# Routed-expert block loop: pair-weight selection moved from the Scalar to the Vector engine, with narrower records, an earlier record prefetch and new slot-reuse waits

A Trainium2 kernel in raw Bass, reviewed for correctness before it was run.

## The reference

~~~python
import numpy as np
import jax
import jax.numpy as jnp
def _softmax(x, axis=-1):
    return jax.nn.softmax(x, axis=axis)
def _gelu(x):
    return jax.nn.gelu(x, approximate=True)
def _silu(x):
    return jax.nn.silu(x)
def _sigmoid(x):
    return jax.nn.sigmoid(x)
def _layernorm(x, axis=-1, eps=1e-05):
    m = jnp.mean(x, axis=axis, keepdims=True)
    v = jnp.var(x, axis=axis, keepdims=True)
    return (x - m) / jnp.sqrt(v + eps)
def _scatter_add(tgt, idx, src, axis=0):
    return tgt.at[idx].add(src)
def _segment_sum(src, seg, n):
    return jax.ops.segment_sum(src, seg, n)
kernel_name = 'mk_adaln_d1_jaxref_r8_2445a7'
def setup_inputs(seed: int=0):
    np.random.seed(seed)
    _w = jnp.asarray
    def _L0_attn_setup():
        import jax, jax.numpy as jnp
        import numpy as np
        EPS = 1e-15
        HEAD_DIM = 32
        PAD_VAL = 1.0
        key = jax.random.key(seed)
        k1, k2, k3, k4 = jax.random.split(key, 4)
        B, N, C = (2, 512, 256)
        s = 1.0 / np.sqrt(C).astype(np.float32)
        x = jax.random.normal(k1, (B, N, C), jnp.float32)
        w_qkv = jax.random.normal(k2, (3 * C, C), jnp.float32) * s
        w_proj = jax.random.normal(k3, (C, C), jnp.float32) * s
        b_proj = jax.random.normal(k4, (C,), jnp.float32) * 0.01
        return {'x': x, 'w_qkv': w_qkv, 'w_proj': w_proj, 'b_proj': b_proj}
    _L0_attn_in = _L0_attn_setup()
    def _L0_ffn_setup():
        import jax, jax.numpy as jnp
        import numpy as np
        H = 256
        M = 176
        E = 32
        TOPK = 6
        G = 8
        TOPK_G = 4
        SH = 2
        B, S = (1, 128)
        key = jax.random.key(seed)
        ks = jax.random.split(key, 9)
        sc = 0.02
        return {'x': jax.random.normal(ks[0], (B, S, H), dtype=jnp.float32), 'w_router': jax.random.normal(ks[1], (H, E), dtype=jnp.float32) * sc, 'corr_bias': jax.random.normal(ks[2], (E,), dtype=jnp.float32) * 0.1, 'gate_w': jax.random.normal(ks[3], (E, H, M), dtype=jnp.float32) * sc, 'up_w': jax.random.normal(ks[4], (E, H, M), dtype=jnp.float32) * sc, 'down_w': jax.random.normal(ks[5], (E, M, H), dtype=jnp.float32) * sc, 'sh_gate_w': jax.random.normal(ks[6], (H, M * SH), dtype=jnp.float32) * sc, 'sh_up_w': jax.random.normal(ks[7], (H, M * SH), dtype=jnp.float32) * sc, 'sh_down_w': jax.random.normal(ks[8], (M * SH, H), dtype=jnp.float32) * sc}
    _L0_ffn_in = _L0_ffn_setup()
    _L0_c = _w((lambda *s: np.random.randn(*s).astype(np.float32) * 0.05)(2, 256))
    _L0_wmod = _w((lambda *s: np.random.randn(*s).astype(np.float32) * 0.05)(256, 6 * 256) * 256 ** (-0.5))
    _d = {'L0_attn_x': _L0_attn_in['x'], 'L0_attn_w_qkv': _L0_attn_in['w_qkv'], 'L0_attn_w_proj': _L0_attn_in['w_proj'], 'L0_attn_b_proj': _L0_attn_in['b_proj'], 'L0_ffn_w_router': _L0_ffn_in['w_router'], 'L0_ffn_corr_bias': _L0_ffn_in['corr_bias'], 'L0_ffn_gate_w': _L0_ffn_in['gate_w'], 'L0_ffn_up_w': _L0_ffn_in['up_w'], 'L0_ffn_down_w': _L0_ffn_in['down_w'], 'L0_ffn_sh_gate_w': _L0_ffn_in['sh_gate_w'], 'L0_ffn_sh_up_w': _L0_ffn_in['sh_up_w'], 'L0_ffn_sh_down_w': _L0_ffn_in['sh_down_w'], 'L0_c': _L0_c, 'L0_wmod': _L0_wmod}
    _x0 = _d['L0_attn_x']
    _d['L0_attn_x'] = jax.random.normal(jax.random.fold_in(jax.random.key(seed), 1), (2, 1024, 256), dtype=_x0.dtype)
    del _x0
    return _d
def reference(L0_attn_x, L0_attn_w_qkv, L0_attn_w_proj, L0_attn_b_proj, L0_ffn_w_router, L0_ffn_corr_bias, L0_ffn_gate_w, L0_ffn_up_w, L0_ffn_down_w, L0_ffn_sh_gate_w, L0_ffn_sh_up_w, L0_ffn_sh_down_w, L0_c, L0_wmod):
    def _L0_attn_ref(x, w_qkv, w_proj, b_proj):
        import jax, jax.numpy as jnp
        import numpy as np
        EPS = 1e-15
        HEAD_DIM = 32
        PAD_VAL = 1.0
        B, N, C = x.shape
        d = HEAD_DIM
        h = C // d
        qkv = (x @ w_qkv.T).reshape(B, N, 3, C)
        q, k, v = (qkv[:, :, 0], qkv[:, :, 1], qkv[:, :, 2])
        def to_heads(t):
            return t.reshape(B, N, h, d).transpose(0, 2, 3, 1)
        q = jax.nn.relu(to_heads(q))
        k = jax.nn.relu(to_heads(k))
        v = to_heads(v)
        v_pad = jnp.pad(v, ((0, 0), (0, 0), (0, 1), (0, 0)), constant_values=PAD_VAL)
        vk = jnp.einsum('bhen,bhdn->bhed', v_pad, k)
        out = jnp.einsum('bhed,bhdn->bhen', vk, q)
        out = out[:, :, :-1] / (out[:, :, -1:] + EPS)
        out = out.reshape(B, C, N).transpose(0, 2, 1)
        return out @ w_proj.T + b_proj
    def _L0_ffn_ref(x, w_router, corr_bias, gate_w, up_w, down_w, sh_gate_w, sh_up_w, sh_down_w):
        import jax, jax.numpy as jnp
        import numpy as np
        H = 256
        M = 176
        E = 32
        TOPK = 6
        G = 8
        TOPK_G = 4
        SH = 2
        B, S = (1, 128)
        b, s, h = x.shape
        xf = x.reshape(-1, h)
        T = xf.shape[0]
        logits = xf @ w_router
        scores = jax.nn.sigmoid(logits)
        sfc = scores + corr_bias
        grp = sfc.reshape(T, G, E // G)
        top2, _ = jax.lax.top_k(grp, 2)
        group_scores = top2.sum(-1)
        _, gidx = jax.lax.top_k(group_scores, TOPK_G)
        group_mask = jax.nn.one_hot(gidx, G, dtype=jnp.float32).sum(axis=1) > 0
        score_mask = jnp.repeat(group_mask, E // G, axis=1)
        masked = jnp.where(score_mask, sfc, -jnp.inf)
        _, topk_idx = jax.lax.top_k(masked, TOPK)
        topk_w = jnp.take_along_axis(scores, topk_idx, axis=1)
        combine = jnp.zeros((T, E), dtype=x.dtype).at[jnp.arange(T)[:, None], topk_idx].add(topk_w)
        g = jnp.einsum('th,ehm->etm', xf, gate_w)
        u = jnp.einsum('th,ehm->etm', xf, up_w)
        eo = jnp.einsum('etm,emh->eth', jax.nn.silu(g) * u, down_w)
        routed = jnp.einsum('te,eth->th', combine, eo)
        shared = jax.nn.silu(xf @ sh_gate_w) * (xf @ sh_up_w) @ sh_down_w
        return (routed + shared).reshape(b, s, h)
    x = L0_attn_x
    mod = (_silu(L0_c) @ L0_wmod).reshape(L0_c.shape[0], 6, 1, -1)
    sa, ca, ga, sb, cb, gb = (mod[:, 0], mod[:, 1], mod[:, 2], mod[:, 3], mod[:, 4], mod[:, 5])
    ga = (2 * (ga >= 0) - 1) * jnp.maximum(jnp.abs(ga), 0.25)
    gb = (2 * (gb >= 0) - 1) * jnp.maximum(jnp.abs(gb), 0.25)
    h = _layernorm(x, axis=-1) * (1 + ca) + sa
    x = x + ga * _L0_attn_ref(h, L0_attn_w_qkv, L0_attn_w_proj, L0_attn_b_proj)
    h = _layernorm(x, axis=-1) * (1 + cb) + sb
    x = x + gb * _L0_ffn_ref(h, L0_ffn_w_router, L0_ffn_corr_bias, L0_ffn_gate_w, L0_ffn_up_w, L0_ffn_down_w, L0_ffn_sh_gate_w, L0_ffn_sh_up_w, L0_ffn_sh_down_w)
    return x
_drawn_inputs = setup_inputs
def setup_inputs(seed=0):
    import zlib
    import numpy as np
    out = dict(_drawn_inputs(seed))
    spreads = {}
    factors = {'L0_attn_w_qkv': 4.927,
     'L0_attn_w_proj': 4.499,
     'L0_attn_b_proj': 8.0,
     'L0_ffn_w_router': 8.0,
     'L0_ffn_corr_bias': 8.0,
     'L0_ffn_gate_w': 8.0,
     'L0_ffn_up_w': 8.0,
     'L0_ffn_down_w': 8.0,
     'L0_ffn_sh_gate_w': 8.0,
     'L0_ffn_sh_up_w': 8.0,
     'L0_ffn_sh_down_w': 8.0,
     'L0_c': 3.778,
     'L0_wmod': 3.798}
    for name, (base, spread) in spreads.items():
        noise = np.random.default_rng([zlib.crc32(name.encode()), seed]).standard_normal(out[name].shape)
        drawn = base * np.exp(spread * noise) if base else spread * noise
        out[name] = jnp.asarray(drawn.astype(out[name].dtype))
    for name, factor in factors.items():
        out[name] = (out[name] * factor).astype(out[name].dtype)
    return out
~~~

## The kernel before

This version passed the check below.

Parts that the change does not touch are left out, as marked.

~~~python
def build_block(nc, x_in, w_qkv, w_proj, b_proj, w_router, corr_bias, gate_w, up_w, down_w,
                sh_gate_w, sh_up_w, sh_down_w, cond, w_mod, out):
    import concourse.bass as bass
    from concourse import mybir
    from contextlib import ExitStack
    f32, i32, u32, bf16 = mybir.dt.float32, mybir.dt.int32, mybir.dt.uint32, mybir.dt.bfloat16
    ALU, ACT, AX = mybir.AluOpType, mybir.ActivationFunctionType, mybir.AxisListType
    P = 128
    B, N, C = x_in.shape
    T = B * N
    NT = T // P
    TB = NT // B
    GT = 4
    NG = TB // GT
    W = GT * P
    KC = C // P
    HD = 32
    NH = C // HD
    HH = NH // KC
    VE = HD + 1
    E, _, M = gate_w.shape
    M2 = 2 * M
    KD = M // 2
    SM = sh_gate_w.shape[1]
    SC = [(a, min(P, SM - a)) for a in range(0, SM, P)]
    TOPK, G, TOPG = 6, 8, 4
    EG = E // G
    NBLK = (T * TOPK - E) // P + E + 1
    TURNS = -(-NBLK // 4)
    FEWEST = T * TOPK // P // 4 - 1
    MAP_W = P + 8
    XW = C + 2 * E
    PAIR_ROWS = T * E
    LN_EPS, DIV_EPS, GUARD = 1e-5, 1e-15, 0.25
    LOW = -1.5e38
    x_v = x_in.rearrange("b (p i) c -> p b i c", p=P)
    out_v = out.rearrange("b (p i) c -> p b i c", p=P)
    ctx = ExitStack()
    with ctx:
        def sb(name, shape, dt=f32):
            return ctx.enter_context(nc.sbuf_tensor(name, shape, dt))
        def sem(name):
            return ctx.enter_context(nc.semaphore(name))
        def shared_part(region, width):
            at = [0]
            def take(n):
                a = at[0]
                at[0] += n
                assert at[0] <= width, (at[0], width)
                return region[:, a:a + n]
            return take
        pair_rows = nc.dram_tensor("pair_rows", (PAIR_ROWS, XW), f32).ap()
        gb_dram = nc.dram_tensor("gate_rows", (1, B * C), f32).ap()
        x1_dram = nc.dram_tensor("x1_rows", (T, C), f32).ap()
        token_sums = [nc.dram_tensor(f"token_sums{a}", (T, C), f32).ap() for a in range(2)]
        x1_tiles = x1_dram.rearrange("(b p i) c -> p b i c", b=B, p=P)
        sums_v = [a.rearrange("(b p i) c -> p b i c", b=B, p=P) for a in token_sums]
        EARLY = 24
        gate_up = sb("gate_up", [P, E * KC * M2])
        gu_v = gate_up[:, :].rearrange("p (e k m) -> p e k m", e=E, k=KC)
        down = sb("down", [P, 2 * E * C])
        dn_v = down[:, :].rearrange("p (m f) -> p m f", m=2)
        XH = sb("XH", [P, NT, XW])
        X = XH[:, :, 0:C]
        score_cols = XH[:, :, C:C + E]
        tok_buf = sb("tok_buf", [P, NT * C])
        xn = tok_buf[:, :].rearrange("p (i c) -> p i c", i=NT)
        h2T = tok_buf[:, :].rearrange("p (b k n) -> p b k n", b=B, k=KC)
        sh_gu = sb("sh_gu", [P, 2, KC, SM])
        sh_dn = sb("sh_dn", [P, len(SC), C])
        router = sb("router", [P, KC, E])
        sT = sb("sT", [P, len(SC), W])
        sh_rows = sb("sh_rows", [P, 2, C])
        zeros = sh_rows[:, :, :].rearrange("p s c -> p (s c)")[:, 0:XW]
        bad_rows = sb("bad_rows", [P, P])[:, :]
        dest = sb("dest", [P, 4], i32)
        rows_i = sb("rows_i", [P, NT, TOPK], i32)
        ident = sb("ident", [P, P])
        iota_e = sb("iota_e", [P, E])
        iota_p = sb("iota_p", [P, 1])
        sigmoid_table = sb("sigmoid_table", [P, 1])
        used = sb("used", [P, E])
        rstd = sb("rstd", [P, NT])
        rstd2 = sb("rstd2", [P, NT])
        minus_half = sb("minus_half", [P, TB])
        modT = sb("modT", [P, 4, B])
        mapf = sb("mapf", [P, 5])
        block = sb("block", [P, 3])
        part = shared_part(down, 2 * E * C)
        wmod_sb = part(KC * 6 * C).rearrange("p (k n) -> p k n", k=KC)
        csT = part(KC * B).rearrange("p (k b) -> p k b", k=KC)
        csB = part(KC * B * P).rearrange("p (k b n) -> p k b n", k=KC, b=B)
        wqkv_raw = part(3 * KC * C).rearrange("p (o c) -> p o c", o=3 * KC)
# ... lines 94 to 123 left out
        mv = part(NT * 2).rearrange("p (i k) -> p i k", i=NT)
        mv2 = part(NT * 2).rearrange("p (i k) -> p i k", i=NT)
        before = part(TB * E).rearrange("p (e i) -> p e i", i=TB)
        pair = part(4 * TB * G).rearrange("p (a m h) -> p a m h", a=2, h=2)
        gs = part(TB * G).rearrange("p (i g) -> p i g", i=TB)
        gmask = part(TB * G).rearrange("p (i g) -> p i g", i=TB)
        top = part(TB * 8).rearrange("p (i k) -> p i k", i=TB)
        top_f = part(TB * 8).rearrange("p (i k) -> p i k", i=TB)
        top_i = part(TB * 8).bitcast(u32).rearrange("p (i k) -> p i k", i=TB)
        part = shared_part(tok_buf, NT * C // 2)
        R = 4
        xg = part(R * C).rearrange("p (s c) -> p s c", s=R)
        xT = part(2 * C).rearrange("p (s k n) -> p s k n", s=2, k=KC)
        aT = part(2 * 2 * P).rearrange("p (s m n) -> p s m n", s=2, m=2)
        part = shared_part(tok_buf[:, NT * C // 2:], NT * C // 2)
        yw = part(R * C).rearrange("p (s c) -> p s c", s=R)
        act_g = part(2 * M).rearrange("p (s m) -> p s m", s=2)
        act = part(2 * M).rearrange("p (s m) -> p s m", s=2)
        rec = part(R * (XW - C)).rearrange("p (s w) -> p s w", s=R)
        pair_weight = part(R)
        map_i = down[96:97, 0:2 * MAP_W + 1].bitcast(i32)
        assert KD <= 96
        gb_again = gate_up[:, 2 * NT * C:2 * NT * C + B * C].rearrange("p (b c) -> p b c", b=B)
        sums = gate_up[:, 0:2 * NT * C].rearrange("p (a i c) -> p a i c", a=2, i=NT)
        banks = [ctx.enter_context(nc.psum_tensor(f"bank{i}", [P, 512], f32)) for i in range(8)]
        filled = [sem(f"bank{i}_filled") for i in range(8)]
        drained = [sem(f"bank{i}_drained") for i in range(8)]
        ld_c, ld_mod, ld_qkv, ld_proj, ld_route, ld_sh = (sem("ld_" + n) for n in ("c", "mod", "qkv", "proj", "route", "shared"))
        ld_mod_rows = sem("ld_mod_rows")
        ld_x = [sem(f"ld_x{i}") for i in range(NT // GT)]
        ld_early, ld_late = sem("ld_early_weights"), sem("ld_late_weights")
        consts, ident_ready = sem("constants_ready"), sem("identity_ready")
        pool_passed = sem("pool_passed_waits")
        dve_own, pool_own = sem("dve_own_steps"), sem("pool_own_steps")
        var_ready, rstd_ready, xn_ready, xb_ready = (sem(n) for n in ("var_ready", "rstd_ready", "xn_ready", "xb_ready"))
        cs_ready, wpT_ready, kv_used = (
            sem(n) for n in ("csB_ready", "gated_projection_ready", "keys_values_used"))
        var2_ready, rstd2_ready, h2_ready = (sem(n) for n in ("var2_ready", "rstd2_ready", "h2_ready"))
        x1_stored = [sem(f"x1_stored{g}") for g in range(NT // GT)]
        x1_back = sem("x1_back")
        sel_ready, recs_ready, dispatched = (sem(n) for n in ("chosen_ready", "rows_ready", "rows_dispatched"))
        zeros_ready, sums_clear, heads_clear = sem("zeros_ready"), sem("token_sums_clear"), sem("segment_heads_clear")
        dest_ready = sem("destinations_ready")
        sh_stored = [sem(f"shared_rows_stored{s}") for s in range(2)]
        mapf_ready = sem("map_columns_ready")
        gb_ready, gb_stored, gb_back = sem("gate_rows_ready"), sem("gate_rows_stored"), sem("gate_rows_back")
        rec_loaded = [sem(f"block_records_loaded{s}") for s in range(R)]
        x_loaded = [sem(f"block_rows_loaded{s}") for s in range(R)]
        weight_ready = sem("pair_weight_ready")
        scattered = [sem(f"scattered{s}") for s in range(R)]
        x_turned, xT_copied, gu_done, silu_done, act_done, act_turned, aT_copied, y_done, y_scaled = (
            sem(n) for n in ("x_turned", "xT_copied", "gate_up_done", "silu_done", "act_done", "act_turned", "aT_copied", "y_done", "y_scaled"))
        OT = 2
        POOL_ADDS = (1, 3, 5, 6)
# ... lines 178 to 285 left out
        def await_read(eng, key):
            eng.wait_ge(free(key), use[key][1])
        def wait(eng, s, value):
            if not isinstance(value, int) or value > 0:
                eng.wait_ge(s, value)
        def first(n):
            return isinstance(n, int) and n == 0
        def load_last_turn(eng):
            return 1 + eng.value_load(map_i[0:1, 2 * MAP_W:2 * MAP_W + 1], min_val=FEWEST - 1, max_val=TURNS - 2)
        def load_values(eng, which, section, turn, first):
            _, values = nc.values_load_multi_w_load_instructions(
                map_i[0:1, bass.ds(section * MAP_W + 1 + first + R * turn, 2 * R)], engines=(which,),
# ... lines 298 to 315 left out
        def _(sp):
# ... lines 317 to 334 left out
            sp.dma_start(token_sums[1].rearrange("(p n) c -> p n c", p=P),
                         zeros[:, 0:C].unsqueeze(1).broadcast_to([P, NT, C])).then_inc(sums_clear, 16)
            def load_gate_up(e0, e1, s):
                for a, w in enumerate((gate_w, up_w)):
# ... lines 339 to 341 left out
            for e in range(0, EARLY, 8):
                load_gate_up(e, e + 8, ld_early)
            sp.dma_start(pair_rows.rearrange("(r e) w -> r e w", e=E)[0:P],
                         zeros[:, :].unsqueeze(1).broadcast_to([P, E, XW])).then_inc(heads_clear, 16)
            sp.wait_ge(gb_ready, B)
            sp.dma_start(gb_dram, gate_rows[0:1, :]).then_inc(gb_stored, 16)
            for b in range(B):
                for g in range(NG):
                    for i in range(GT - 2, GT):
                        await_read(sp, ("proj", b, g * GT + i))
                    t = b * TB + g * GT
                    sp.dma_start(x1_tiles[:, b, g * GT:(g + 1) * GT, :], X[:, t:t + GT, :]).then_inc(x1_stored[t // GT], 16)
            sp.wait_ge(h2_ready, NT)
            sp.wait_ge(gb_stored, 16)
            for m in range(2):
                sp.dma_start(dn_v[0:KD, m, :].rearrange("p (e c) -> p e c", e=E),
                             down_w[:, m * KD:(m + 1) * KD, :].rearrange("e p c -> p e c")).then_inc(ld_late, 16)
            SP = mybir.EngineType.SP
            sp.wait_ge(recs_ready, 2 * B)
            sp.wait_ge(mapf_ready, 1)
            load_gate_up(EARLY, E, ld_late)
            await_read(sp, ("map",))
            sp.wait_ge(dispatched, 16 * NT * TOPK)
            def load_rows(c, col):
                sp.dma_start(xg[:, c, :], pair_rows[bass.DynSlice(col, P, E), 0:C]).then_inc(x_loaded[c], 16)
            def load_records(c, col):
                sp.dma_start(rec[:, c, :], pair_rows[bass.DynSlice(col, P, E), C:XW]).then_inc(rec_loaded[c], 16)
            cols = load_values(sp, SP, 1, 0, 0)
            for c in range(R):
                load_rows(c, cols[c])
            def step(turn, last):
                cols = load_values(sp, SP, 1, turn, 0)
                for c in range(R):
                    if not last:
                        sp.wait_ge(x_turned, R * turn + c + 1)
                        load_rows(c, cols[c + R])
                    wait(sp, scattered[c], 16 * turn)
                    load_records(c, cols[c])
                if isinstance(turn, int) and turn == 0:
                    for g in range(NT // GT):
                        t = g * GT
                        sp.dma_start(X[:, t:t + GT, :], x1_tiles[:, t // TB, t % TB:t % TB + GT, :]).then_inc(x1_back, 16)
            last_turn = blocks(sp, step)
            def fetch_sums(a, g):
                t = g * OT
                sp.dma_start(sums[:, a, t:t + OT, :], sums_v[a][:, t // TB, t % TB:t % TB + OT, :]).then_inc(fetched[g], 16)
            early = 2
            for a in range(2):
                for s in range(a, R, 2):
                    sp.wait_ge(scattered[s], 16 * last_turn + 16)
                for g in range(early):
                    fetch_sums(a, g)
                if a == 0:
                    sp.dma_start(gb_again.rearrange("p b c -> p (b c)"), gb_dram.partition_broadcast(P)).then_inc(gb_back, 16)
            for g in range(early, NT // OT):
                for a in range(2):
# ... lines 398 to 404 left out
        def _(pool):
# ... lines 406 to 410 left out
            nc.gpsimd.memset(sh_rows[:, :, :], 0.0).then_inc(zeros_ready, 1)
            link(nc.gpsimd.memset(ident[:, :], 0.0))
            nc.gpsimd.affine_select(out=ident[:, :], in_=ident[:, :], compare_op=ALU.not_equal, fill=1.0,
                                    base=0, pattern=[[-1, P]], channel_multiplier=1).then_inc(ident_ready, 1)
# ... lines 415 to 426 left out
            nc.gpsimd.iota(iota_e[:, :], [[1, E]], base=0, channel_multiplier=0,
                           allow_small_or_imprecise_dtypes=True).then_inc(consts, 1)
            nc.gpsimd.iota(iota_p[:, :], [[1, 1]], base=0, channel_multiplier=1,
                           allow_small_or_imprecise_dtypes=True).then_inc(consts, 1)
            nc.gpsimd.memset(vv[:, :, :, HD:VE], 1.0).then_inc(consts, 1)
            link(nc.gpsimd.memset(XH[:, :, C + E:XW], 0.0))
# ... lines 433 to 437 left out
            nc.gpsimd.iota(iota_n[:, :], [[P, NT]], base=0, channel_multiplier=0,
                           allow_small_or_imprecise_dtypes=True).then_inc(consts, 1)
            nc.gpsimd.memset(nd, 0.0).then_inc(consts, 1)
            link(nc.gpsimd.memset(later[:, :, :], 1.0))
# ... lines 442 to 452 left out
            def dispatch(a, z):
                for n in range(a, z):
                    t, k = n // TOPK, n % TOPK
                    pool.wait_ge(recs_ready, t // GT + 1)
                    nc.gpsimd.indirect_dma_start(
                        out=pair_rows, out_offset=bass.IndirectOffsetOnAxis(ap=rows_i[:, t, k:k + 1], axis=0),
                        in_=XH[:, t, :], in_offset=None).then_inc(dispatched, 16)
            second_deviation(0, 0)
            second_deviation(0, 1)
# ... lines 462 to 470 left out
            def scatter(c, n, turns):
                pool.wait_ge(y_scaled, n + 1)
                pool.wait_ge(dest_ready, n + 1)
                wait(pool, scattered[(c - 2) % R], 16 * turns)
                pool.sem_inc(pool_passed, 1)
                nc.gpsimd.indirect_dma_start(
                    out=token_sums[c % 2], out_offset=bass.IndirectOffsetOnAxis(ap=dest[:, c:c + 1], axis=0),
                    in_=yw[:, c, :], in_offset=None, bounds_check=T - 1, oob_is_err=False,
                    compute_op=ALU.add).then_inc(scattered[c], 16)
            def step(turn, last):
                for c in range(R):
# ... lines 482 to 492 left out
        def _(act_e):
# ... lines 494 to 496 left out
            for g in range(2 * KC):
                key = ("wT", g)
                ps = await_result(act_e, key)
                n = 3 * C // 2
                nc.scalar.activation(wT[:, g // 2, (g % 2) * n:(g % 2 + 1) * n], ps[:, 0:n], ACT.Copy).then_inc(free(key), 1)
            def tokens(b, g):
                for k in range(KC):
# ... lines 504 to 519 left out
            def tile(b, i):
# ... lines 521 to 531 left out
                nc.scalar.activation(vv[:, t % 2, :, 0:HD], ps[:, C:2 * C].rearrange("p (h e) -> p h e", h=NH),
                                     ACT.Copy).then_inc(free(key), 1)
            def tiles(b, g):
                for i in range(g * GT, (g + 1) * GT):
                    tile(b, i)
            def attend(b):
                for i in range(TB):
# ... lines 539 to 542 left out
                    nc.scalar.activation(oT[:, i % 2], ps[:, 0:C].rearrange("p (k n) -> p k n", k=KC),
                                         ACT.Copy).then_inc(free(key), 1)
                    if b == 0:
                        beside(i + 1)
# ... lines 547 to 555 left out
            def turned(b, g):
                for k in range(KC):
                    key = ("h2T", b, g, k)
                    ps = await_result(act_e, key)
                    nc.scalar.activation(h2T[:, b, k, g * W:(g + 1) * W], ps[:, :], ACT.Copy).then_inc(free(key), 1)
            def scores(b):
                key = ("router", b)
# ... lines 563 to 572 left out
            def shared_rows(b, g):
                for i in range(g * GT, (g + 1) * GT):
# ... lines 575 to 577 left out
                    if t == 0:
                        act_e.wait_ge(sums_clear, 16)
                        act_e.wait_ge(heads_clear, 16)
                    wait(act_e, sh_stored[t % 2], 16 * (t // 2))
                    nc.scalar.activation(sh_rows[:, t % 2, :], ps[:, 0:C], ACT.Copy).then_inc(free(key), 1)
                    await_read(act_e, key)
                    act_e.dma_start(sums_v[0][:, b, i, :], sh_rows[:, t % 2, :]).then_inc(sh_stored[t % 2], 16)
# ... lines 585 to 600 left out
            load_sigmoid()
            for g in range(NG):
                turned(1, g)
            scores(1)
            for b in range(B):
                for g in range(NG):
                    hidden(b, g)
                    shared_rows(b, g)
            def silu(c, n):
                act_e.wait_ge(gu_done, n + 1)
                if not isinstance(n, int) or n >= 2:
                    act_e.wait_ge(act_done, n - 1)
                nc.scalar.activation(act_g[:, c % 2, :], banks[1 + c % 2][:, 0:M], ACT.Silu).then_inc(silu_done, 1)
            def copy_act(c, n):
                act_e.wait_ge(act_turned, n + 1)
                wait(act_e, y_done, n - 1)
                nc.scalar.activation(aT[0:KD, c % 2, :, :], banks[3][0:KD, 0:2 * P].rearrange("p (m n) -> p m n", m=2),
                                     ACT.Copy).then_inc(aT_copied, 1)
            def pick_weight(c, turn, e):
                act_e.wait_ge(rec_loaded[c], 16 * turn + 16)
                nc.scalar.activation(pair_weight[:, c:c + 1], rec[:, c, bass.ds(e, 1)], ACT.Copy).then_inc(weight_ready, 1)
            def weigh(c, n):
                act_e.wait_ge(y_done, n + 1)
                act_e.wait_ge(weight_ready, n + 1)
                nc.scalar.activation(yw[:, c, :], banks[4 + c % 2][:, 0:C], ACT.Copy,
                                     scale=pair_weight[:, c:c + 1]).then_inc(y_scaled, 1)
            await_read(act_e, ("map",))
            silu(0, 0)
            A = mybir.EngineType.Activation
            def step(turn, last):
                experts = load_values(act_e, A, 0, turn, 0)
                for c in range(R):
                    n = R * turn + c
                    if not last or c + 1 < R:
                        silu(c + 1, n + 1)
                    copy_act(c, n)
                    if not first(n):
                        weigh((c - 1) % R, n - 1)
                    pick_weight(c, turn, experts[c])
                    if last and c == R - 1:
                        weigh(c, n)
            blocks(act_e, step)
        @program.vector
        def _(dve):
            done = [0]
            def link(ins):
                done[0] += 1
                ins.then_inc(dve_own, 1)
                dve.wait_ge(dve_own, done[0])
            def mark(ins):
                done[0] += 1
                ins.then_inc(dve_own, 1)
                return done[0]
            def after(count):
                dve.wait_ge(dve_own, count)
            def link_free(ins, key):
                ins.then_inc(free(key), 1)
                await_read(dve, key)
            V = nc.vector
# ... lines 660 to 664 left out
            def normalise(g):
                dve.wait_ge(rstd_ready, g + 1)
                dve.wait_ge(var_ready, (g + 1) * GT)
                for t in range(g * GT, (g + 1) * GT):
                    V.tensor_scalar(xn[:, t, :], X[:, t, :], mv[:, t, 0:1], rstd[:, t:t + 1],
                                    ALU.subtract, ALU.mult).then_inc(xn_ready, 1)
            first_norm(0)
            normalise(0)
            await_read(dve, ("c",))
            V.tensor_copy(csB, csT.unsqueeze(3).broadcast_to([P, KC, B, P])).then_inc(cs_ready, 1)
            ps = await_result(dve, ("modT",))
            link(V.tensor_copy(modT[:, 0:KC, :], ps[:, 0:KC * B].rearrange("p (k b) -> p k b", k=KC)))
            V.tensor_scalar(modT[:, KC:2 * KC, :], ps[:, KC * B:2 * KC * B].rearrange("p (k b) -> p k b", k=KC),
                            1.0, None, ALU.add).then_inc(free(("modT",)), 1)
            for g in range(1, NT // GT):
                first_norm(g)
            for g in range(1, NT // GT):
                normalise(g)
            for b in range(B):
                for s in range(2):
# ... lines 685 to 691 left out
                    link(V.tensor_scalar(gate, src, 0.0, 2.0, ALU.is_ge, ALU.mult))
                    V.tensor_scalar(rows[:, b, 1 + s, :], other, float(s), None, ALU.add).then_inc(free(key), 1)
                    link(V.scalar_tensor_tensor(out=gate, in0=gate, scalar=-1.0, in1=rows[:, b, 3, :],
                                                op0=ALU.add, op1=ALU.mult))
# ... lines 696 to 703 left out
            link(V.tensor_tensor(bga[:, 1, :], bga[:, 0, :], rows[:, 1, 0, :], ALU.mult))
            V.tensor_tensor(bga[:, 0, :], bga[:, 0, :], rows[:, 0, 0, :], ALU.mult).then_inc(wpT_ready, 1)
            def attend(b):
                for k in range(KC):
# ... lines 708 to 720 left out
            def tile_step(b, i):
# ... lines 722 to 738 left out
                if heads_here:
# ... lines 740 to 742 left out
                    V.tensor_tensor(o[:, i % 2, :].rearrange("p (h e) -> p h e", h=NH), heads[:, :, 0:HD],
                                    rden[:, i % 2, :].unsqueeze(2).broadcast_to([P, NH, HD]), ALU.mult).then_inc(free(heads_key), 1)
                if rows_here:
                    after(statistics)
                    V.bn_aggr(mv2[:, t, :], stats[:, t, :]).then_inc(var2_ready, 1)
            def second_norm(b, g):
# ... lines 749 to 756 left out
                for i in range(g * GT, (g + 1) * GT):
                    t = b * TB + i
                    V.scalar_tensor_tensor(out=X[:, t, :], in0=X[:, t, :], scalar=rstd2[:, t:t + 1],
                                           in1=rows[:, b, 1, :], op0=ALU.mult, op1=ALU.add).then_inc(h2_ready, 1)
            def over(ap, shape, axis):
                return ap.unsqueeze(axis).broadcast_to(shape)
# ... lines 763 to 831 left out
            def hidden(b, g):
                for m, (a, n) in enumerate(SC):
                    key = ("su", b, g, m)
                    ps = await_result(dve, key)
                    await_read(dve, ("sg", b, g, m))
                    V.tensor_tensor(sT[0:n, m, :], sT[0:n, m, :], ps[0:n, :], ALU.mult).then_inc(free(key), 1)
            attend(0)
            choose(0)
# ... lines 840 to 844 left out
            shape = [P, E, NT]
            link(V.tensor_tensor(more, used[:, :].unsqueeze(2).broadcast_to(shape),
                                 iota_n[:, :].unsqueeze(1).broadcast_to(shape), ALU.is_gt))
            link(V.tensor_reduce(seg[:, 0, :], more, AX.X, ALU.add))
            link(V.memset(seg[:, 2, :], 1.0))
            link(V.tensor_tensor_scan(seg[:, 1, :], seg[:, 2, :], seg[:, 0, :], 0.0, ALU.mult, ALU.add))
            link(V.tensor_tensor(seg[:, 0, :], seg[:, 1, :], seg[:, 0, :], ALU.subtract))
            link(V.tensor_scalar(seg[:, 2, :], seg[:, 1, :], iota_p[:, 0:1], None, ALU.is_le))
            link(V.tensor_reduce(mapf[:, 0:1], seg[:, 2, :], AX.X, ALU.add))
            link(V.tensor_scalar(mapf[:, 0:1], mapf[:, 0:1], float(E - 1), None, ALU.min))
            link(V.tensor_scalar(seg[:, 3, :], iota_e[:, :], mapf[:, 0:1], None, ALU.is_equal))
            link(V.tensor_tensor(seg[:, 0, :], seg[:, 3, :], seg[:, 0, :], ALU.mult))
            link(V.tensor_reduce(block[:, 0:1], seg[:, 0, :], AX.X, ALU.add))
            link(V.tensor_tensor(seg[:, 3, :], seg[:, 3, :], used[:, :], ALU.mult))
            link(V.tensor_reduce(block[:, 1:2], seg[:, 3, :], AX.X, ALU.add))
            link(V.tensor_scalar(block[:, 0:1], iota_p[:, 0:1], block[:, 0:1], float(P), ALU.subtract, ALU.mult))
            link(V.tensor_scalar(block[:, 2:3], block[:, 1:2], -float(P), 0.0, ALU.add, ALU.max))
            link(V.tensor_tensor(block[:, 2:3], block[:, 2:3], block[:, 0:1], ALU.min))
            V.tensor_tensor(mapf[:, 3:4], block[:, 0:1], block[:, 2:3], ALU.subtract)
            V.tensor_tensor(mapf[:, 4:5], block[:, 1:2], block[:, 2:3], ALU.subtract)
            link(V.scalar_tensor_tensor(out=mapf[:, 1:2], in0=block[:, 2:3], scalar=float(E), in1=mapf[:, 0:1],
                                        op0=ALU.mult, op1=ALU.add))
            link(V.tensor_scalar(seg[:, 3, 0:TURNS], iota_e[:, 0:TURNS], float(R), None, ALU.mult))
            link(V.tensor_scalar(seg[:, 3, 0:TURNS], seg[:, 3, 0:TURNS], seg[:, 1, E - 1:E], None, ALU.is_lt))
            link(V.tensor_reduce(mapf[:, 2:3], seg[:, 3, 0:TURNS], AX.X, ALU.add))
            V.tensor_scalar(mapf[:, 2:3], mapf[:, 2:3], -2.0, None, ALU.add).then_inc(mapf_ready, 1)
            dve.wait_ge(mapf_ready, 1)
            hidden(0, 1)
            await_computed(dve, ("map",))
            link(V.memset(map_i, 0))
            link(V.tensor_copy(map_i[0:1, 2 * MAP_W:2 * MAP_W + 1], mapf[0:1, 2:3]))
            ps = await_result(dve, ("map",))
            link(V.tensor_scalar(bad_rows, ps[:, 2 * P:3 * P], iota_p[:, 0:1], None, ALU.is_gt))
            link(V.scalar_tensor_tensor(out=bad_rows, in0=ps[:, 3 * P:4 * P], scalar=iota_p[:, 0:1], in1=bad_rows,
                                        op0=ALU.is_le, op1=ALU.max))
            link(V.tensor_scalar(bad_rows, bad_rows, float(T), None, ALU.mult))
            V.tensor_copy(map_i[0:1, 0:2 * MAP_W].rearrange("p (a n) -> p a n", a=2)[:, :, 1:P + 1],
                          ps[0:1, 0:2 * P].rearrange("p (a n) -> p a n", a=2)).then_inc(free(("map",)), 1)
            await_read(dve, ("map",))
            for g in range(NG):
                hidden(1, g)
            def copy_x(c, n):
                dve.wait_ge(x_turned, n + 1)
                if not isinstance(n, int) or n >= 2:
                    dve.wait_ge(gu_done, n - 1)
                V.tensor_copy(xT[:, c % 2], banks[0][:, 0:C].rearrange("p (k n) -> p k n", k=KC)).then_inc(xT_copied, 1)
            def multiply(c, n):
                dve.wait_ge(silu_done, n + 1)
                if not isinstance(n, int) or n >= 2:
                    dve.wait_ge(act_turned, n - 1)
                V.tensor_tensor(act[:, c % 2, :], act_g[:, c % 2, :], banks[1 + c % 2][:, M:M2], ALU.mult).then_inc(act_done, 1)
            def bound_tokens(c, turn, n):
                dve.wait_ge(rec_loaded[c], 16 * turn + 16)
                V.tensor_tensor(dest[:, c:c + 1], rec[:, c, E:E + 1].bitcast(i32), bad_rows[:, bass.ds(n, 1)],
                                ALU.max).then_inc(dest_ready, 1)
            for c in range(2):
                copy_x(c, c)
            multiply(0, 0)
            def step(turn, last):
                for c in range(R):
                    n = R * turn + c
                    if not first(n):
                        bound_tokens((c - 1) % R, turn - (c == 0), n - 1)
                    if not last or c + 2 < R:
                        copy_x(c, n + 2)
                    if not last or c + 1 < R:
                        multiply(c + 1, n + 1)
                    if last and c == R - 1:
                        bound_tokens(c, turn, n)
            blocks(dve, step)
            dve.wait_ge(x1_back, 16 * (NT // GT))
            dve.wait_ge(gb_back, 16)
            for g in range(NT // OT):
                rows_g = slice(g * OT, (g + 1) * OT)
                total = sums[:, 0, rows_g, :]
                if g in POOL_ADDS:
                    dve.wait_ge(pool_added, POOL_ADDS.index(g) + 1)
                else:
                    dve.wait_ge(fetched[g], 32)
                    link(V.tensor_tensor(total, total, sums[:, 1, rows_g, :], ALU.add))
                link(V.tensor_tensor(total, total, over(gb_again[:, g * OT // TB, :], [P, OT, C], 1), ALU.mult))
                V.tensor_tensor(X[:, rows_g, :], X[:, rows_g, :], total, ALU.add).then_inc(out_ready, 1)
        @program.tensor
        def _(pe):
            mm = nc.tensor.matmul
            def turn(out_ap, in_ap):
                return nc.tensor.transpose(out_ap, in_ap, ident[:, :])
            pe.wait_ge(ident_ready, 1)
            pe.wait_ge(ld_c, 16)
            ps = fill(pe, ("c",))
            for k in range(KC):
                last = nc.tensor.transpose(ps[:, k * B:(k + 1) * B], c_row[:, k * P:(k + 1) * P], ident[0:B, 0:B])
            last.then_inc(full(("c",)), 1)
            pe.wait_ge(ld_qkv, 16)
# ... lines 939 to 970 left out
            def outer(b, i):
                t = b * TB + i
                drained_by(("kv", b, i))
                for k in range(KC):
                    if i == 0:
                        wait(pe, drained[6 + k], use[("vk", b, k)][1] - 1)
                    last = mm(of(("vk", b, k))[:, 0:HH * VE], kk[:, t % 2, k * P:(k + 1) * P],
                              vv[:, t % 2, k * HH:(k + 1) * HH, :], start=i == 0, stop=i == TB - 1)
# ... lines 979 to 1131 left out
                    turn_h2(0, 1)
                    route(0, 1)
                tile(1, i)
            outer(1, GT - 1)
            head(1, 1)
            ranks(0)
            tiles(1, 1)
            attend(1)
            for g in range(NG):
                turn_h2(1, g)
                route(1, g)
            hidden(0, 0)
            ranks(1)
            shared_rows(0, 0)
            hidden(0, 1)
            shared_rows(0, 1)
            pe.wait_ge(mapf_ready, 1)
            ps = fill(pe, ("map",))
            for a in range(2):
                mm(ps[0:1, a * P:(a + 1) * P], mapf[:, a:a + 1], ident[:, :], start=True, stop=True)
            for a in range(2):
                last = mm(ps[:, (2 + a) * P:(3 + a) * P], mapf[:, 3 + a:4 + a].broadcast_to([P, P]), ident[:, :],
                          start=True, stop=True)
            last.then_inc(full(("map",)), 1)
            for g in range(NG):
                hidden(1, g)
                shared_rows(1, g)
            for bank in range(8):
                pe.wait_ge(drained[bank], uses[bank])
            pe.wait_ge(ld_early, 16 * EARLY // 8 * 2 * KC)
            pe.wait_ge(ld_late, 16 * (2 + 2 * KC))
            def turn_x(s, n, turn):
                pe.wait_ge(x_loaded[s], 16 * (turn + 1))
                wait(pe, xT_copied, n)
                for k in range(KC):
                    last = nc.tensor.transpose(banks[0][:, k * P:(k + 1) * P], xg[:, s, k * P:(k + 1) * P], ident[:, :])
                last.then_inc(x_turned, 1)
            def gate_and_up(c, n, e):
                pe.wait_ge(xT_copied, n + 1)
                for k in range(KC):
                    last = mm(banks[1 + c % 2][:, 0:M2], xT[:, c % 2, k, :],
                              gate_up[:, bass.ds(e * (KC * M2) + k * M2, M2)], start=k == 0, stop=k == KC - 1)
                last.then_inc(gu_done, 1)
            def turn_act(c, n):
                pe.wait_ge(act_done, n + 1)
                wait(pe, aT_copied, n)
                for m in range(2):
                    last = nc.tensor.transpose(banks[3][0:KD, m * P:(m + 1) * P], act[:, c % 2, m * KD:(m + 1) * KD], ident[:, :])
                last.then_inc(act_turned, 1)
            def down_rows(c, n, e):
                pe.wait_ge(aT_copied, n + 1)
                wait(pe, y_scaled, n - 1)
                for m in range(2):
                    last = mm(banks[4 + c % 2][:, 0:C], aT[0:KD, c % 2, m, :],
                              down[0:KD, bass.ds(e * C + m * E * C, C)], start=m == 0, stop=m == 1)
                last.then_inc(y_done, 1)
            PE = mybir.EngineType.PE
# ... lines 1189 to 1207 left out
_INS = ['L0_attn_x', 'L0_attn_w_qkv', 'L0_attn_w_proj', 'L0_attn_b_proj', 'L0_ffn_w_router', 'L0_ffn_corr_bias',
        'L0_ffn_gate_w', 'L0_ffn_up_w', 'L0_ffn_down_w', 'L0_ffn_sh_gate_w', 'L0_ffn_sh_up_w', 'L0_ffn_sh_down_w',
        'L0_c', 'L0_wmod']
def kernel(**inputs):
# ... lines 1212 to 1217 left out
    for name in _INS:
        a = _np.ascontiguousarray(inputs[name])
        arrays[f"in_{name}"] = a
        args.append(nc.dram_tensor(f"in_{name}", a.shape, _mybir.dt.from_np(a.dtype), kind="ExternalInput").ap())
    shape = inputs["L0_attn_x"].shape
    args.append(nc.dram_tensor("out_0", shape, _mybir.dt.float32, kind="ExternalOutput").ap())
# ... lines 1224 to 1227 left out
~~~

## The change

The change takes the pick of each pair's routing weight off ScalarE, which needed a register-loaded expert number in every block. VectorE now compares `iota_e` with a per-block column `own_expert`, multiplies by the record's scores and sums into `pair_weight`. The same column, shifted by `-2T` for rows outside the block, gives those rows weight zero and sends their scatter index out of bounds. Records shrink to `E + 1` columns and are fetched one block ahead, and slot reuse is ordered by `dest_ready` and `pool_passed` instead of by SP waiting for each scatter.

~~~diff
--- before.py
+++ after.py
@@ -29,8 +29,9 @@
     TURNS = -(-NBLK // 4)
     FEWEST = T * TOPK // P // 4 - 1
     MAP_W = P + 8
     XW = C + 2 * E
+    REC = E + 1
     PAIR_ROWS = T * E
     LN_EPS, DIV_EPS, GUARD = 1e-5, 1e-15, 0.25
     LOW = -1.5e38
     x_v = x_in.rearrange("b (p i) c -> p b i c", p=P)
@@ -71,9 +72,9 @@
         router = sb("router", [P, KC, E])
         sT = sb("sT", [P, len(SC), W])
         sh_rows = sb("sh_rows", [P, 2, C])
         zeros = sh_rows[:, :, :].rearrange("p s c -> p (s c)")[:, 0:XW]
-        bad_rows = sb("bad_rows", [P, P])[:, :]
+        own_expert = sb("own_expert", [P, P])[:, :]
         dest = sb("dest", [P, 4], i32)
         rows_i = sb("rows_i", [P, NT, TOPK], i32)
         ident = sb("ident", [P, P])
         iota_e = sb("iota_e", [P, E])
@@ -138,10 +139,11 @@
         part = shared_part(tok_buf[:, NT * C // 2:], NT * C // 2)
         yw = part(R * C).rearrange("p (s c) -> p s c", s=R)
         act_g = part(2 * M).rearrange("p (s m) -> p s m", s=2)
         act = part(2 * M).rearrange("p (s m) -> p s m", s=2)
-        rec = part(R * (XW - C)).rearrange("p (s w) -> p s w", s=R)
+        rec = part(R * REC).rearrange("p (s w) -> p s w", s=R)
         pair_weight = part(R)
+        picked = part(E)
         map_i = down[96:97, 0:2 * MAP_W + 1].bitcast(i32)
         assert KD <= 96
         gb_again = gate_up[:, 2 * NT * C:2 * NT * C + B * C].rearrange("p (b c) -> p b c", b=B)
         sums = gate_up[:, 0:2 * NT * C].rearrange("p (a i c) -> p a i c", a=2, i=NT)
@@ -364,20 +366,24 @@
             sp.wait_ge(dispatched, 16 * NT * TOPK)
             def load_rows(c, col):
                 sp.dma_start(xg[:, c, :], pair_rows[bass.DynSlice(col, P, E), 0:C]).then_inc(x_loaded[c], 16)
             def load_records(c, col):
-                sp.dma_start(rec[:, c, :], pair_rows[bass.DynSlice(col, P, E), C:XW]).then_inc(rec_loaded[c], 16)
+                sp.dma_start(rec[:, c, :], pair_rows[bass.DynSlice(col, P, E), C:C + REC]).then_inc(rec_loaded[c], 16)
             cols = load_values(sp, SP, 1, 0, 0)
             for c in range(R):
                 load_rows(c, cols[c])
+            load_records(0, cols[0])
             def step(turn, last):
                 cols = load_values(sp, SP, 1, turn, 0)
                 for c in range(R):
+                    n = R * turn + c
                     if not last:
-                        sp.wait_ge(x_turned, R * turn + c + 1)
+                        sp.wait_ge(x_turned, n + 1)
                         load_rows(c, cols[c + R])
-                    wait(sp, scattered[c], 16 * turn)
-                    load_records(c, cols[c])
+                    if not last or c + 1 < R:
+                        if not isinstance(n, int) or n + 1 >= R:
+                            sp.wait_ge(dest_ready, n + 2 - R)
+                        load_records((c + 1) % R, cols[c + 1])
                 if isinstance(turn, int) and turn == 0:
                     for g in range(NT // GT):
                         t = g * GT
                         sp.dma_start(X[:, t:t + GT, :], x1_tiles[:, t // TB, t % TB:t % TB + GT, :]).then_inc(x1_back, 16)
@@ -615,29 +621,25 @@
                 act_e.wait_ge(act_turned, n + 1)
                 wait(act_e, y_done, n - 1)
                 nc.scalar.activation(aT[0:KD, c % 2, :, :], banks[3][0:KD, 0:2 * P].rearrange("p (m n) -> p m n", m=2),
                                      ACT.Copy).then_inc(aT_copied, 1)
-            def pick_weight(c, turn, e):
-                act_e.wait_ge(rec_loaded[c], 16 * turn + 16)
-                nc.scalar.activation(pair_weight[:, c:c + 1], rec[:, c, bass.ds(e, 1)], ACT.Copy).then_inc(weight_ready, 1)
             def weigh(c, n):
                 act_e.wait_ge(y_done, n + 1)
                 act_e.wait_ge(weight_ready, n + 1)
+                if not isinstance(n, int) or n >= R:
+                    act_e.wait_ge(pool_passed, n - 1)
                 nc.scalar.activation(yw[:, c, :], banks[4 + c % 2][:, 0:C], ACT.Copy,
                                      scale=pair_weight[:, c:c + 1]).then_inc(y_scaled, 1)
             await_read(act_e, ("map",))
             silu(0, 0)
-            A = mybir.EngineType.Activation
             def step(turn, last):
-                experts = load_values(act_e, A, 0, turn, 0)
                 for c in range(R):
                     n = R * turn + c
                     if not last or c + 1 < R:
                         silu(c + 1, n + 1)
                     copy_act(c, n)
                     if not first(n):
                         weigh((c - 1) % R, n - 1)
-                    pick_weight(c, turn, experts[c])
                     if last and c == R - 1:
                         weigh(c, n)
             blocks(act_e, step)
         @program.vector
@@ -873,12 +875,13 @@
             await_computed(dve, ("map",))
             link(V.memset(map_i, 0))
             link(V.tensor_copy(map_i[0:1, 2 * MAP_W:2 * MAP_W + 1], mapf[0:1, 2:3]))
             ps = await_result(dve, ("map",))
-            link(V.tensor_scalar(bad_rows, ps[:, 2 * P:3 * P], iota_p[:, 0:1], None, ALU.is_gt))
-            link(V.scalar_tensor_tensor(out=bad_rows, in0=ps[:, 3 * P:4 * P], scalar=iota_p[:, 0:1], in1=bad_rows,
+            link(V.tensor_scalar(own_expert, ps[:, 2 * P:3 * P], iota_p[:, 0:1], None, ALU.is_gt))
+            link(V.scalar_tensor_tensor(out=own_expert, in0=ps[:, 3 * P:4 * P], scalar=iota_p[:, 0:1], in1=own_expert,
                                         op0=ALU.is_le, op1=ALU.max))
-            link(V.tensor_scalar(bad_rows, bad_rows, float(T), None, ALU.mult))
+            link(V.scalar_tensor_tensor(out=own_expert, in0=own_expert, scalar=-float(2 * T), in1=ps[:, 0:P],
+                                        op0=ALU.mult, op1=ALU.add))
             V.tensor_copy(map_i[0:1, 0:2 * MAP_W].rearrange("p (a n) -> p a n", a=2)[:, :, 1:P + 1],
                           ps[0:1, 0:2 * P].rearrange("p (a n) -> p a n", a=2)).then_inc(free(("map",)), 1)
             await_read(dve, ("map",))
             for g in range(NG):
@@ -892,26 +895,33 @@
                 dve.wait_ge(silu_done, n + 1)
                 if not isinstance(n, int) or n >= 2:
                     dve.wait_ge(act_turned, n - 1)
                 V.tensor_tensor(act[:, c % 2, :], act_g[:, c % 2, :], banks[1 + c % 2][:, M:M2], ALU.mult).then_inc(act_done, 1)
-            def bound_tokens(c, turn, n):
+            def pick_weight(c, turn, n):
                 dve.wait_ge(rec_loaded[c], 16 * turn + 16)
-                V.tensor_tensor(dest[:, c:c + 1], rec[:, c, E:E + 1].bitcast(i32), bad_rows[:, bass.ds(n, 1)],
-                                ALU.max).then_inc(dest_ready, 1)
+                V.scalar_tensor_tensor(out=picked, in0=iota_e[:, :], scalar=own_expert[:, bass.ds(n, 1)], in1=rec[:, c, 0:E],
+                                       op0=ALU.is_equal, op1=ALU.mult,
+                                       accum_out=pair_weight[:, c:c + 1]).then_inc(weight_ready, 1)
+            def bound_tokens(c, n):
+                if not isinstance(n, int) or n >= R:
+                    dve.wait_ge(pool_passed, n - 1)
+                V.scalar_tensor_tensor(out=dest[:, c:c + 1], in0=own_expert[:, bass.ds(n, 1)], scalar=-1.0,
+                                       in1=rec[:, c, E:E + 1].bitcast(i32), op0=ALU.mult, op1=ALU.max).then_inc(dest_ready, 1)
             for c in range(2):
                 copy_x(c, c)
             multiply(0, 0)
             def step(turn, last):
                 for c in range(R):
                     n = R * turn + c
-                    if not first(n):
-                        bound_tokens((c - 1) % R, turn - (c == 0), n - 1)
                     if not last or c + 2 < R:
                         copy_x(c, n + 2)
                     if not last or c + 1 < R:
                         multiply(c + 1, n + 1)
+                    if not first(n):
+                        bound_tokens((c - 1) % R, n - 1)
+                    pick_weight(c, turn, n)
                     if last and c == R - 1:
-                        bound_tokens(c, turn, n)
+                        bound_tokens(c, n)
             blocks(dve, step)
             dve.wait_ge(x1_back, 16 * (NT // GT))
             dve.wait_ge(gb_back, 16)
             for g in range(NT // OT):
@@ -1146,10 +1156,10 @@
             hidden(0, 1)
             shared_rows(0, 1)
             pe.wait_ge(mapf_ready, 1)
             ps = fill(pe, ("map",))
-            for a in range(2):
-                mm(ps[0:1, a * P:(a + 1) * P], mapf[:, a:a + 1], ident[:, :], start=True, stop=True)
+            mm(ps[:, 0:P], mapf[:, 0:1].broadcast_to([P, P]), ident[:, :], start=True, stop=True)
+            mm(ps[0:1, P:2 * P], mapf[:, 1:2], ident[:, :], start=True, stop=True)
             for a in range(2):
                 last = mm(ps[:, (2 + a) * P:(3 + a) * P], mapf[:, 3 + a:4 + a].broadcast_to([P, P]), ident[:, :],
                           start=True, stop=True)
             last.then_inc(full(("map",)), 1)
~~~

## The check

The check is the build for the chip, then a run in the instruction-level simulator with its race detector on. The run must end, and the outputs must be finite and agree with the reference within bounds. The ways it can end:

A. it passes
B. a data race: two accesses to the same memory (SBUF, PSUM or DRAM) that nothing orders, a PSUM bank conflict among them
C. a semaphore race: a wait that different increments can meet, or an increment or clear that is not ordered with a wait and can change what the wait sees
D. deadlock or hang: instructions wait on each other for ever, whether the build finds the cycle, the simulator stops, or the run times out
E. NaN or inf turns up in an output or on the way
F. wrong values: finite, but they differ from the reference by more than the check allows
G. a read of memory that was never written or still holds another tile's data, or an access out of bounds
H. the build refuses the kernel: no space, an operand or instruction that the hardware rules do not allow, or a check of the builder such as low-precision accumulation
I. the chip stops the program with an error

## The review, before the run

**Least trusted: the new prologue load `load_records(0, cols[0])`.**

`rec` lies in the second half of `tok_buf`. With NT=16 and C=256, that half starts at column 2048. Before `rec` come `yw` (1024), `act_g` (352) and `act` (352), so `rec[:, 0, :]` covers offsets 1728..1760 of the half.

The same bytes belong to `h2T`, viewed as `(b k n)` with b=2, k=2, n=1024. The second half is b=1. Offset 1728 is k=1, n=704, so the load overwrites `h2T[:, 1, 1, 704:737]`, part of group g=1 (n 512..1023).

The shared expert reads that group in PE's `hidden(1, 1)`. The elided PE body must take `h2T` as input, because `sT` is `[hidden, W]`. PE issues it after the map:
- `ps = fill(pe, ("map",))`
- then `for g in range(NG): hidden(1, g); shared_rows(1, g)`.

Before the new load, SP waits on these:
- `recs_ready` and `mapf_ready`, which precede the map.
- `await_read(sp, ("map",))`, which DVE signals before its own `hidden(1, g)` loop.
- `dispatched`, which comes from Pool DMAs that depend on `recs_ready`.

None of these follows PE's `hidden(1, *)`. A DMA write and a PE read of the same SBUF bytes are therefore unordered.

In the old code, the first `load_records` came after `sp.wait_ge(x_turned, 1)`. PE reaches its first `x_turned` only after `pe.wait_ge(drained[bank], uses[bank])` over all banks, so `h2T` was finished. The prologue `load_rows` is safe because `xg` is in the first half (b=0), whose readers precede the map. The new line borrows that permission for the wrong half. Even if dispatch usually takes longer than the shared expert, that is timing and not an ordering edge. The later loads, slots 1..3, still follow `x_turned`.

**Other places checked**
- `rec` reuse: the load of block n+1 waits `dest_ready >= n-2`, which is `bound_tokens(n-3)`, the last reader of that slot. `pick_weight(n-3)` is earlier on DVE. Safe.
- `cols[c+1]` at c=3 is `cols[4]`, the next turn's first block; `2 * R` values are loaded. Safe.
- `rec_loaded[c]`: the next load of a slot is issued only after DVE passed the previous wait. Safe.
- `yw` and `dest` reuse: `pool_passed >= n-1` means `scatter(n-2)` passed its waits, so `scatter(n-4)` landed. Safe.
- `pair_weight` reuse at n=4: `multiply(1, 5)` waits `silu_done >= 6`, and that silu follows `weigh(0)` on ACT. From n=5 the `pool_passed` wait covers it.
- Deadlock: at trip n DVE needs `scatter(n-3)` to have passed its waits. That rests on DVE trips up to n-2 and ACT trip n-2. No cycle found.
- `scattered[c]`: Pool waits for block n at block n+2, before it issues n+4 on the same semaphore. SP's final total is unchanged.
- `picked` is rewritten every block with no semaphore between the writes. This is a same-engine write after write, and nobody reads it. It is a second, smaller suspicion of the same kind.
- Space: 1728+132+4+32 = 1896 of 2048 columns.
- Map matmuls: each is a single-matmul group with `start=True`, in disjoint columns of one bank. The Trainium skill's PSUM page says `first_mm` clears bits and not data, so the earlier columns survive.
- Values: an own row gives `max(-e, token) = token`. A bad row gives at least 4096-31, beyond `T - 1` = 2047, so the bounds check drops it. Its weight is 0 because no `iota_e` value is negative. Records are finite through `heads_clear`.
- `REC = E + 1` keeps the scores and the token column.
- Build: `accum_out` on `scalar_tensor_tensor` and a register-offset pointer scalar `own_expert[:, bass.ds(n, 1)]` are new forms here. This is a moderate doubt.

Chances: A 9%, B 76%, C 2%, D 2%, E 1%, F 2%, G 1%, H 6%, I 1%.

Forecast: B.

## The result

The version failed with a data race.

~~~text
RaceCondition: Single-core race (core 0)
WRITE(tok_buf) without proper synchronization with prior op READ(tok_buf) which is PE instruction #418, but this WRITE is only synchronized with PE instructions through #382. The current op is SDMA packets on HWDGE queue of SP (qSPDynamicHW) engines 0,1,2,3,4,5,6,7,8,9,10,11,12,13,14,15 (#46 on engine 0).
Prior Instruction I-3751 :  PE Matmult out=[dt.float32@bank1_set:[[512, 96], [1, 512]]] in=[dt.float32@tok_buf_set+3584:[[4096, 128], [1, 512]], dt.float32@sh_gu_set+1312:[[1408, 128], [1, 96]]] start_tensor_calc=False stop_tensor_calc=True tile_size=(128, 128) tile_position=(0, 0)  update:S[bank1_filled]++1
Current Instruction I-151 :  SP DMACopy out=[dt.float32@tok_buf_set+3776:[[4096, 128], [1, 33]], R64[SP_bcreg0_lo:SP_bcreg0_hi]] in=[dt.float32@pair_rows_set:R[SP_tmp_149][[10240, 128], [1, 33]], R64[SP_bcreg0_lo:SP_bcreg0_hi]] queue=qSPDynamicHW mode=Copy oob_is_err=True cce_op=AluOpType.bypass single_packet=False ant_dge_precooked=True  update:S[block_records_loaded0]+=16
~~~

## The repair

A later version passed the same check. Against the failing version:

~~~diff
--- before.py
+++ after.py
@@ -136,19 +136,18 @@
         xg = part(R * C).rearrange("p (s c) -> p s c", s=R)
         xT = part(2 * C).rearrange("p (s k n) -> p s k n", s=2, k=KC)
         aT = part(2 * 2 * P).rearrange("p (s m n) -> p s m n", s=2, m=2)
         part = shared_part(tok_buf[:, NT * C // 2:], NT * C // 2)
         yw = part(R * C).rearrange("p (s c) -> p s c", s=R)
         act_g = part(2 * M).rearrange("p (s m) -> p s m", s=2)
         act = part(2 * M).rearrange("p (s m) -> p s m", s=2)
         rec = part(R * REC).rearrange("p (s w) -> p s w", s=R)
         pair_weight = part(R)
-        picked = part(E)
         map_i = down[96:97, 0:2 * MAP_W + 1].bitcast(i32)
         assert KD <= 96
         gb_again = gate_up[:, 2 * NT * C:2 * NT * C + B * C].rearrange("p (b c) -> p b c", b=B)
         sums = gate_up[:, 0:2 * NT * C].rearrange("p (a i c) -> p a i c", a=2, i=NT)
         banks = [ctx.enter_context(nc.psum_tensor(f"bank{i}", [P, 512], f32)) for i in range(8)]
         filled = [sem(f"bank{i}_filled") for i in range(8)]
         drained = [sem(f"bank{i}_drained") for i in range(8)]
         ld_c, ld_mod, ld_qkv, ld_proj, ld_route, ld_sh = (sem("ld_" + n) for n in ("c", "mod", "qkv", "proj", "route", "shared"))
         ld_mod_rows = sem("ld_mod_rows")
@@ -365,26 +364,27 @@
             await_read(sp, ("map",))
             sp.wait_ge(dispatched, 16 * NT * TOPK)
             def load_rows(c, col):
                 sp.dma_start(xg[:, c, :], pair_rows[bass.DynSlice(col, P, E), 0:C]).then_inc(x_loaded[c], 16)
             def load_records(c, col):
                 sp.dma_start(rec[:, c, :], pair_rows[bass.DynSlice(col, P, E), C:C + REC]).then_inc(rec_loaded[c], 16)
             cols = load_values(sp, SP, 1, 0, 0)
             for c in range(R):
                 load_rows(c, cols[c])
-            load_records(0, cols[0])
             def step(turn, last):
                 cols = load_values(sp, SP, 1, turn, 0)
                 for c in range(R):
                     n = R * turn + c
                     if not last:
                         sp.wait_ge(x_turned, n + 1)
                         load_rows(c, cols[c + R])
+                    if first(n):
+                        load_records(c, cols[c])
                     if not last or c + 1 < R:
                         if not isinstance(n, int) or n + 1 >= R:
                             sp.wait_ge(dest_ready, n + 2 - R)
                         load_records((c + 1) % R, cols[c + 1])
                 if isinstance(turn, int) and turn == 0:
                     for g in range(NT // GT):
                         t = g * GT
                         sp.dma_start(X[:, t:t + GT, :], x1_tiles[:, t // TB, t % TB:t % TB + GT, :]).then_inc(x1_back, 16)
             last_turn = blocks(sp, step)
@@ -892,19 +892,19 @@
                     dve.wait_ge(gu_done, n - 1)
                 V.tensor_copy(xT[:, c % 2], banks[0][:, 0:C].rearrange("p (k n) -> p k n", k=KC)).then_inc(xT_copied, 1)
             def multiply(c, n):
                 dve.wait_ge(silu_done, n + 1)
                 if not isinstance(n, int) or n >= 2:
                     dve.wait_ge(act_turned, n - 1)
                 V.tensor_tensor(act[:, c % 2, :], act_g[:, c % 2, :], banks[1 + c % 2][:, M:M2], ALU.mult).then_inc(act_done, 1)
             def pick_weight(c, turn, n):
                 dve.wait_ge(rec_loaded[c], 16 * turn + 16)
-                V.scalar_tensor_tensor(out=picked, in0=iota_e[:, :], scalar=own_expert[:, bass.ds(n, 1)], in1=rec[:, c, 0:E],
+                V.scalar_tensor_tensor(out=rec[:, c, 0:E], in0=iota_e[:, :], scalar=own_expert[:, bass.ds(n, 1)], in1=rec[:, c, 0:E],
                                        op0=ALU.is_equal, op1=ALU.mult,
                                        accum_out=pair_weight[:, c:c + 1]).then_inc(weight_ready, 1)
             def bound_tokens(c, n):
                 if not isinstance(n, int) or n >= R:
                     dve.wait_ge(pool_passed, n - 1)
                 V.scalar_tensor_tensor(out=dest[:, c:c + 1], in0=own_expert[:, bass.ds(n, 1)], scalar=-1.0,
                                        in1=rec[:, c, E:E + 1].bitcast(i32), op0=ALU.mult, op1=ALU.max).then_inc(dest_ready, 1)
             for c in range(2):
                 copy_x(c, c)
~~~

## Which parts matter

Each of these was run through the same check:

- only the part of the repair at lines 374 to 374 (from `load_records(0, cols[0])`) of the failing version: deadlocked ("DeadlockException: Deadlock detected! / simulate(): machine quiescent with 7 timeline(s) still parked — deadlock: /   core 0 I-1118: parked on SemWait { wait: SyncWait { sync_type: semaphore, id: 183, ant_name: Some("y_scaled"), wait_mode: sem_ge_imm, wait_value: Some(1), wait_reg: None }, receive_overhead_ns: 8 }")
- only the part of the repair at lines 382 to 382 (from `if not last or c + 1 < R:`) of the failing version: failed with a data race, as before
- only the part of the repair at lines 901 to 901 (from `V.scalar_tensor_tensor(out=picked, in0=iota_e[:, :], scalar=own_expert`) of the failing version: failed with a data race, as before
- the repair without its part at lines 145 to 145 (from `picked = part(E)`) of the failing version: passed the check
- the repair without its part at lines 374 to 374 (from `load_records(0, cols[0])`) of the failing version: failed with a data race, as before
- the repair without its part at lines 382 to 382 (from `if not last or c + 1 < R:`) of the failing version: deadlocked ("DeadlockException: Deadlock detected! / simulate(): machine quiescent with 7 timeline(s) still parked — deadlock: /   core 0 I-1118: parked on SemWait { wait: SyncWait { sync_type: semaphore, id: 183, ant_name: Some("y_scaled"), wait_mode: sem_ge_imm, wait_value: Some(1), wait_reg: None }, receive_overhead_ns: 8 }")

## Why

**The fault.** The failing version adds `load_records(0, cols[0])` to SP's prologue, right after the four `load_rows` calls and before the block loop. This DMA writes `rec[:, 0, :]`, which shares bytes with `h2T` in `tok_buf`.

**The addresses.**
- `rec` is carved from the second half of `tok_buf`, which starts at column 2048. `yw` (4·256), `act_g` (2·176) and `act` (2·176) come first, so slot 0 starts at 2048 + 1728 = 3776 and spans 33 columns. The tool prints `tok_buf_set+3776` with a run of 33.
- The prior read is `tok_buf_set+3584`, 512 columns wide. Under the view `(b k n)` with k=2 and n=1024, 3584 = 2048 + 1024 + 512, which is b=1, k=1, n=512..1023. That is the second k chunk of group g=1.
- Its weights are `sh_gu_set+1312` = 3·352 + 256, so the read uses the second weight matrix, k=1, third column chunk of 96. It belongs to `hidden(1, 1)`.
- The DMA would overwrite `h2T[:, 1, 1, 704:737]`, which lies inside that read.

**The order.** On PE the map matmuls come first, and `for g in range(NG)` with `hidden(1, g)` follows. SP's last engine-related permission is `await_read(sp, ("map",))`, besides `recs_ready`, `mapf_ready` and `dispatched`. All of these can be met while PE still has `hidden(1, *)` ahead of it. The message agrees: the write is ordered with PE only through #382, and the read is #418.

The old kernel issued its first record load after `sp.wait_ge(x_turned, ...)`. PE increments `x_turned` only after `pe.wait_ge(drained[bank], uses[bank])` over all banks, later in code than every `hidden`. The `load_rows` calls may stay in the prologue because `xg` is in the first half, whose b=0 readers precede the map on PE. The repaired version keeps them there and passes.

**The repair.** Two parts act together. One deletes the prologue load. The other adds `if first(n): load_records(c, cols[c])` after the `x_turned` wait of block 0, which restores the missing edge. This cures the fault rather than silencing the check.

The runs of parts agree:
- Adding the new load while keeping the old one still races. The full repair without the deletion races too.
- Deleting without adding deadlocks. In code order, DVE's `pick_weight` of block 0 stands before `bound_tokens` of block 0, and it waits for `rec_loaded[0]` to reach 16. SP's first load of slot 0 then stands in trip c=3, after `sp.wait_ge(dest_ready, n + 2 - R)`, which is 1. The first `dest_ready` increment is that same `bound_tokens`, so DVE and SP wait on each other. `weight_ready` stays at 0, ACT never finishes `weigh(0, 0)`, and `y_scaled` never reaches 1, the value the report shows being waited for. Whether I-1118 is Pool's scatter or PE's `down_rows` is not shown.

**The `picked` lines.** Removing `picked = part(E)` has nothing to do with the fault: the repair without that part passes. Writing the elementwise result into `rec[:, c, 0:E]` does not remove this race, since alone it fails as before.

Whether that second change is needed at all is not settled. Moving the load while still writing to `picked` was not run. The report names only one race, so it does not show whether the unsynchronised rewriting of `picked` in every block would be reported next.

## On a chip

It could do harm on a chip. The Trainium skill's overview page says the engines run in parallel and that unsynchronised access to the same memory is a real hazard, so if the DMA landed first, the shared expert for up to 33 tokens of the second batch would use score and token columns in place of their k=1 half of `h2T`, giving wrong values. Whether the dispatch wait is in practice always longer than the shared expert is not shown by any run.

## The review in hindsight

The forecast was B and the cause was named exactly: `load_records(0, cols[0])` against PE's `hidden(1, 1)`.

The deciding step was converting the offset of `rec` in its half of `tok_buf` (1728) into `h2T` coordinates, giving `h2T[:, 1, 1, 704:737]`. The review then listed the nearest waits SP makes before the load and asked whether any follows PE's `hidden(1, *)`. The tool's 3776 and 3584..4095 match that arithmetic.

It also separated `load_rows` from the new load by which half of the buffer each one writes. The passing repair bears this out, since it keeps the first in place and moves only the second. Its remark that the old load stood behind `x_turned` points to the same edge that the repair restores.

The "second, smaller suspicion" about `picked` is neither confirmed nor refuted by the runs shown. The repair changes that output, but no run keeps the old output with the load moved. The review's other safe findings on this code are consistent with the repaired version passing.

## What to carry to other kernels

When a load is moved earlier, list every earlier view of the destination bytes and find the last reader and the last writer of each, then check that the waits before the new position can be met only after those accesses. Neighbouring loads that are safe in the same place prove nothing if they write another part of a shared buffer. A wait that was written for another purpose, such as the `x_turned` wait here, may also be the only edge protecting a reused region. When such a load is moved later again, add it at the new place in the same edit: deleting it alone deadlocked here.
